# A change to a kernel

A Trainium2 kernel in raw Bass. Each change is traced through the code before it is run; then its result is given, and at the end why.

## The inputs

From the reference program:

~~~python
kernel_name = 'mk_adaln_d1_jaxref_r8_1b7f66'
_drawn_inputs = setup_inputs
def setup_inputs(seed: int=0):
    np.random.seed(seed)
    _w = jnp.asarray
    def _L0_attn_setup():
        import jax, jax.numpy as jnp
        import numpy as np
        B, T, C = (2, 256, 128)
        DIM, H = (128, 16)
        HD = DIM // H
        key = jax.random.key(seed)
        ks = jax.random.split(key, 6)
        s_in = 1.0 / np.sqrt(C)
        s_proj = 1.0 / np.sqrt(DIM)
        return {'x': jax.random.normal(ks[0], (B, T, C), dtype=jnp.float32), 'Wqkv': jax.random.normal(ks[1], (C, 3 * DIM), dtype=jnp.float32) * s_in, 'bqkv': jnp.zeros((3 * DIM,), dtype=jnp.float32), 'r_sigma': jnp.float32(0.1), 'Wproj': jax.random.normal(ks[2], (DIM, C), dtype=jnp.float32) * s_proj, 'bproj': jnp.zeros((C,), dtype=jnp.float32)}
    _L0_attn_in = _L0_attn_setup()
    def _L0_ffn_setup():
        import jax, jax.numpy as jnp
        import numpy as np
        B, T, D_IN, D_OUT = (4, 256, 128, 128)
        N_EXPERTS, N_ACTIVE = (8, 2)
        key = jax.random.key(seed)
        k1, k2, k3, k4, k5 = jax.random.split(key, 5)
        s_in = 1.0 / np.sqrt(D_IN)
        x = jax.random.normal(k1, (B, T, D_IN), dtype=jnp.float32)
        w_router = jax.random.uniform(k2, (N_EXPERTS, D_IN), jnp.float32, -s_in, s_in)
        b_router = jax.random.uniform(k3, (N_EXPERTS,), jnp.float32, -s_in, s_in)
        w_experts = jax.random.uniform(k4, (N_EXPERTS, D_OUT, D_IN), jnp.float32, -s_in, s_in)
        b_experts = jax.random.uniform(k5, (N_EXPERTS, D_OUT), jnp.float32, -s_in, s_in)
        return {'x': x, 'w_router': w_router, 'b_router': b_router, 'w_experts': w_experts, 'b_experts': b_experts}
    _L0_ffn_in = _L0_ffn_setup()
    _L0_c = _w((lambda *s: np.random.randn(*s).astype(np.float32) * 0.05)(16, 128))
    _L0_wmod = _w((lambda *s: np.random.randn(*s).astype(np.float32) * 0.05)(128, 6 * 128) * 128 ** (-0.5))
    _d = {'L0_attn_x': _L0_attn_in['x'], 'L0_attn_Wqkv': _L0_attn_in['Wqkv'], 'L0_attn_bqkv': _L0_attn_in['bqkv'], 'L0_attn_r_sigma': _L0_attn_in['r_sigma'], 'L0_attn_Wproj': _L0_attn_in['Wproj'], 'L0_attn_bproj': _L0_attn_in['bproj'], 'L0_ffn_w_router': _L0_ffn_in['w_router'], 'L0_ffn_b_router': _L0_ffn_in['b_router'], 'L0_ffn_w_experts': _L0_ffn_in['w_experts'], 'L0_ffn_b_experts': _L0_ffn_in['b_experts'], 'L0_c': _L0_c, 'L0_wmod': _L0_wmod}
    _x0 = _d['L0_attn_x']
    _d['L0_attn_x'] = jax.random.normal(jax.random.fold_in(jax.random.key(seed), 1), (16, 256, 128), dtype=_x0.dtype)
    del _x0
    return _d
def setup_inputs(seed=0):
    import zlib
    import numpy as np
    out = dict(_drawn_inputs(seed))
    spreads = {'L0_attn_bqkv': (0.0, 0.1), 'L0_attn_bproj': (0.0, 0.614)}
    factors = {'L0_ffn_b_experts': 8.0}
    for name, (base, spread) in spreads.items():
        noise = np.random.default_rng([zlib.crc32(name.encode()), seed]).standard_normal(out[name].shape)
        drawn = base * np.exp(spread * noise) if base else spread * noise
        out[name] = jnp.asarray(drawn.astype(out[name].dtype))
    for name, factor in factors.items():
        out[name] = (out[name] * factor).astype(out[name].dtype)
    return out
~~~

## The kernel

This version passes the check below. Parts that the changes do not touch are left out, as marked.

~~~python
from contextlib import ExitStack
import concourse.bass as bass
from concourse import mybir
F32 = mybir.dt.float32
F32R = mybir.dt.float32r
U32 = mybir.dt.uint32
ALU = mybir.AluOpType
ACT = mybir.ActivationFunctionType
AX = mybir.AxisListType
LN_EPS = 1e-5
GATE_MIN = 0.25
def adaln_block(nc, x, w_qkv, b_qkv, sigma, w_proj, b_proj, w_router, b_router, w_experts, b_experts, cond, w_mod, out):
    NB, T, C = x.shape
    P = 128
    NT = T // P
    NE = w_router.shape[0]
    HD = 8
    H = C // HD
    R = 4
# ... lines 20 to 22 left out
    NC = 4
    EC = NE // NC
    STEPS = NE * NT
# ... lines 26 to 30 left out
    with ExitStack() as ctx:
        def sb(name, shape, dt=F32):
            return ctx.enter_context(nc.sbuf_tensor(name, shape, dt))
        def sem(name):
            return ctx.enter_context(nc.semaphore(name))
        scores = ctx.enter_context(nc.psum_tensor("scores", [P, R, NT * T], F32))
        att_ps = ctx.enter_context(nc.psum_tensor("att_ps", [P, 512], F32))
        ffn_ps = ctx.enter_context(nc.psum_tensor("ffn_ps", [P, 512], F32))
        mid_ps = ctx.enter_context(nc.psum_tensor("mid_ps", [P, 512], F32))
        qkv_ps = ctx.enter_context(nc.psum_tensor("qkv_ps", [P, 512], F32))
        x_all = sb("x_all", [P, NB, NT * C])
        rb_all = sb("rb_all", [P, NB, 3 * C])
        ident = sb("ident", [P, P])
# ... lines 44 to 67 left out
        shift_col = sb("shift_col", [P, 2, NB])
# ... lines 69 to 82 left out
        xn = sb("xn", [P, 2, NT * C])
        h1 = sb("h1", [P, T])
        qkf = sb("qkf", [P, 2, T])
        sq = sb("sq", [P, 2, T])
        hl = sb("hl", [P, 4, T], F32R)
        norm_hi = sb("norm_hi", [P, T], F32R)
        norm_parts = sb("norm_parts", [P, T], F32R)
        st = sb("st", [P, 2, G, 2 * T], F32R)
        vpad = sb("vpad", [P, 2, NT, H, VH])
        probs = sb("probs", [P, G, R, NT * T])
        o_sb = sb("o_sb", [P, T])
        wg = sb("wg", [P, C])
        x2n = sb("x2n", [P, 2, NT * C])
        h2 = sb("h2", [P, T])
        h2_hi = sb("h2_hi", [P, 2, T], F32R)
        h2_lo = sb("h2_lo", [P, 2, T], F32R)
# ... lines 99 to 103 left out
        mask_t = sb("mask_t", [2 * NE, T], F32R)
# ... lines 105 to 136 left out
        vpad1_ok = sem("vpad1_ok")
# ... lines 138 to 165 left out
        h1_ok = sem("h1_ok")
# ... lines 167 to 175 left out
        v_ok = sem("v_ok")
# ... lines 177 to 181 left out
        o_ok = sem("o_ok")
# ... lines 183 to 185 left out
        x1_ok = sem("x1_ok")
# ... lines 187 to 193 left out
        h2_parts = sem("h2_parts")
# ... lines 195 to 197 left out
        logit_ok = sem("logit_ok")
        top_ok = sem("top_ok")
        topi_ok = sem("topi_ok")
        eq_ok = sem("eq_ok")
        mask_ok = sem("mask_ok")
        m_ps = sem("m_ps")
        m_sb = sem("m_sb")
        b_ps = sem("b_ps")
        acc_init = sem("acc_init")
        f_ps = sem("f_ps")
        acc_step = sem("acc_step")
        gated_ok = sem("gated_ok")
        res_ok = sem("res_ok")
        prod_ok = sem("prod_ok")
        sum_ok = sem("sum_ok")
        bias_sb_ok = sem("bias_sb_ok")
        bias_res = sem("bias_res")
        last_gated = sem("last_gated")
# ... lines 216 to 228 stand in the diff
            return mid_ps if b < NB - 1 else scores[:, 2, :]
        def b_bank(b):
            return mid_ps[:, 0:NT * C] if b < NB - 1 else scores[:, 2, 0:NT * C]
        def norm_tile(b):
            return (slice(0, NN), slice(0, T)) if b == 0 else (slice(0, P), slice(0, P))
        def stacked(b):
            return 16 * (7 * (b // 2 + 1) - (2 if b % 2 == 0 else 0))
        def steps(b, n):
            return STEPS * b + n - (STEPS // 2 if b == NB - 1 else 0)
        hl_f = hl[:, :, :].bitcast(F32)
        st_f = st[:, :, :, :].bitcast(F32)
        np_f = norm_parts[:, :].bitcast(F32)
        block = ctx.enter_context(nc.Block())
        @block.sync
        def _(sp):
# ... lines 244 to 256 left out
            def stack(b):
# ... lines 258 to 268 left out
                if b == 0:
                    sp.dma_start(st_f[11:P:16, par, :, T:2 * T], np_f[NN // 2:NN, :]).then_inc(done, 16)
                else:
                    for t in range(NT):
                        sp.dma_start(st_f[3:P:16, par, :, t * P:(t + 1) * P], np_f[2 * t * ROWS:(2 * t + 1) * ROWS, 0:P]).then_inc(done, 16)
                        sp.dma_start(st_f[11:P:16, par, :, T + t * P:T + (t + 1) * P],
# ... lines 275 to 295 left out
        def _(pool):
            nc.gpsimd.memset(ident[:, :], 0.0).then_inc(ident_z, 1)
            pool.wait_ge(ident_z, 1)
            nc.gpsimd.affine_select(out=ident[:, :], in_=ident[:, :], compare_op=ALU.not_equal, fill=1.0, base=0,
# ... lines 300 to 306 left out
            def preset(par, half):
                nc.gpsimd.tensor_copy(st[:, par, :, half * T:(half + 1) * T],
                                      ones_col[:, half:half + 1].unsqueeze(1).broadcast_to([P, G, T])).then_inc(st_ok[par], 1)
# ... lines 310 to 314 left out
            def normalise(b, par):
                pool.wait_ge(rstd1, b + 1)
                for t in range(NT):
                    i = nc.gpsimd.tensor_scalar(xn[:, par, t * C:(t + 1) * C], x_all[:, b, t * C:(t + 1) * C],
                                                stats[:, 0, par, 3 * t + 1:3 * t + 2], rstd[:, 0, t:t + 1], ALU.subtract, ALU.mult)
                i.then_inc(xn_ok, 1)
            def gate(b):
                par = b % 2
                pool.wait_ge(acc_step, STEPS * (b + 1))
# ... lines 324 to 337 left out
            def step(k):
                par = k % 2
                if has(k + 2) and k != 0:
# ... lines 341 to 343 left out
                    if k == -1:
                        normalise(k + 2, par)
# ... lines 346 to 357 left out
                if has(k + 2) and k >= 0:
                    normalise(k + 2, par)
# ... lines 360 to 363 left out
            def tail():
# ... lines 365 to 368 left out
                nc.gpsimd.tensor_tensor(h2_lo[:, b % 2, :], h2[:, :], h2_hi[:, b % 2, :].bitcast(F32), ALU.subtract).then_inc(h2_parts, 1)
                q = (b - 1) % 2
                pool.wait_ge(acc_step, steps(b - 1, STEPS // 2))
# ... lines 372 to 391 left out
        def _(act):
# ... lines 393 to 397 left out
            nc.scalar.activation(silu_t[:, 0, :], ffn_ps[:, 0:NB], ACT.Exp, scale=-1.0).then_inc(c_exp, 1)
# ... lines 399 to 409 left out
            def norm_high(b):
                act.wait_ge(n_ps, b + 1)
                nc.scalar.copy(norm_hi[norm_tile(b)], qkv_ps[norm_tile(b)]).then_inc(nh_ok, 1)
# ... lines 413 to 416 left out
            def first_norm_rows():
                act.wait_ge(norm_ok, 1)
                nc.scalar.dma_start(st_f[3:P:16, 0, :, 0:T], np_f[0:NN // 2, :]).then_inc(st_in[0], 16)
            def exp(k, g, half):
                n = G * k + g
                act.wait_ge((qk_a, qk_b)[half], n + 1)
                if k > 0:
                    act.wait_ge(pv_done, n - G + 1)
                nc.scalar.activation(probs[:, g, 2 * half:2 * half + 2, :], scores[:, 2 * half:2 * half + 2, :], ACT.Exp,
                                     scale=two_sigma).then_inc((exp_a, exp_b)[half], 1)
            def start_acc(b):
                act.wait_ge(b_ps, b + 1)
                if b >= 2:
                    act.wait_ge(gated_ok, b - 1)
                nc.scalar.copy(acc[:, b % 2, :, :].rearrange("p t c -> p (t c)"), b_bank(b)).then_inc(acc_init, 1)
            def heads_out(b):
                act.wait_ge(pv_done, G * (b + 1))
# ... lines 434 to 452 stand in the diff
                    nc.scalar.mul(sig[:, 1:2], sig[:, 0:1], 2.0).then_inc(sig_ok, 1)
                    first_low_rows()
                    first_norm_rows()
                    act.wait_ge(sig_ok, 1)
                    nc.scalar.reg_load(two_sigma, sig[0:1, 1:2].bitcast(U32))
                    act.wait_ge(ld_be, 32)
# ... lines 459 to 475 stand in the diff
                    exp(k, 3, 1)
                if has(k + 2):
# ... lines 478 to 485 stand in the diff
                mask_rows(b - 1)
                start_acc(b - 1)
                second_norm(b)
                act.wait_ge(h2_ok, NB)
                nc.scalar.copy(h2_hi[:, b % 2, :], h2[:, :]).then_inc(h2_hi_ok, 1)
                for c in (NC - 2, NC - 1):
                    act.wait_ge(f_ps, NC * (b - 1) + c + 1)
                    for e in range(EC):
                        for t in range(NT):
                            i = nc.scalar.mul(prod[:, EC * (c - NC // 2) + e, t, :], f_bank(b - 1, c)[:, (t * EC + e) * C:(t * EC + e + 1) * C],
                                              mask[:, (b - 1) % 2, t, 0, EC * c + e:EC * c + e + 1].bitcast(F32))
                        i.then_inc(prod_ok, 1)
                mask_rows(b)
                act.wait_ge(b_ps, b + 1)
                nc.scalar.copy(last_bias[:, :, :].rearrange("p t c -> p (t c)"), b_bank(b)).then_inc(bias_sb_ok, 1)
# ... lines 501 to 505 left out
        def _(dve):
            v = nc.vector
            def columns():
                v.tensor_reduce(ones_col[:, 0:1], ident[:, 11:P:16], AX.X, ALU.add)
                v.tensor_reduce(ones_col[:, 1:2], ident[:, 3:P:16], AX.X, ALU.add).then_inc(cols_ok, 1)
            def silu():
# ... lines 512 to 516 left out
                v.tensor_tensor(s_t[:, :], ffn_ps[:, 0:NB], silu_t[:, 1, :], ALU.mult).then_inc(c_silu, 1)
            def modulation(n):
                dve.wait_ge((mod_ps, mod2_ps)[n], 1)
                cols = mid_ps[:, 2 * n * NB:2 * (n + 1) * NB].rearrange("p (m b) -> p m b", m=2)
                done = (mod_sb, mod2_sb)[n]
                v.tensor_copy(shift_col[:, n, :], cols[:, 0, :]).then_inc(done, 1)
                v.tensor_scalar(scale_col[:, n, :], cols[:, 1, :], 1.0, float(C) ** 0.5, ALU.add, ALU.mult).then_inc(done, 1)
            def first_normalise():
                dve.wait_ge(rstd1, 1)
                for t in range(NT):
                    i = v.tensor_scalar(xn[:, 0, t * C:(t + 1) * C], x_all[:, 0, t * C:(t + 1) * C],
# ... lines 528 to 534 left out
            def bias_columns():
                dve.wait_ge(ld_bq, 16)
                for a in range(2):
                    i = v.tensor_tensor(bq_pick[:, a, :].rearrange("p (r g d) -> p r g d", r=R, g=G),
                                        ident[:, :].rearrange("p (r d g) -> p r g d", r=R, d=HD),
                                        bq_all[:, a * C:(a + 1) * C].rearrange("p (r g d) -> p r g d", r=R, g=G), ALU.mult)
                i.then_inc(bq_pick_ok, 1)
                v.tensor_reduce(nw_pick[:, :, :], ident[:, :].rearrange("p (r d g) -> p r g d", r=R, d=HD), AX.X, ALU.add).then_inc(nw_pick_ok, 1)
# ... lines 543 to 548 left out
                v.tensor_reduce(lo_col[:, :], ident[:, :].rearrange("p (m i g) -> p i m g", i=2, g=G)[:, 1, :, :], AX.XY, ALU.add, negate=True).then_inc(nw_ok, 1)
                v.tensor_reduce(be_col[:, :], ident[:, NE:2 * NE], AX.X, ALU.add, negate=True).then_inc(nw_ok, 1)
                v.tensor_copy(ident_r[:, :], ident[:, :]).then_inc(ident_r_ok, 1)
            def gate_rows():
                dve.wait_ge(gate_ps, 1)
                gates = scores[0:NB, 1, 0:2 * C].rearrange("b (m c) -> b m c", m=2)
# ... lines 555 to 565 left out
            def expert_weights(half):
                if half == 0:
                    dve.wait_ge(wet_ps, 1)
                    v.tensor_copy(wr_t[:, :], att_ps[:, 2 * C:2 * C + NE]).then_inc(wr_sb_ok, 1)
                    v.tensor_copy(we_t[:, 0:512], ffn_ps[:, :])
                else:
                    v.tensor_copy(we_t[:, 512:2 * 512], mid_ps[:, :]).then_inc(wet_sb, 1)
# ... lines 573 to 577 left out
            def experts(b, c):
                q = b % 2
                bank = f_bank(b, c)
                dve.wait_ge(f_ps, NC * b + c + 1)
                for e in range(EC):
                    for t in range(NT):
                        j = NT * (EC * c + e) + t
                        y = bank[:, (t * EC + e) * C:(t * EC + e + 1) * C]
                        m = mask[:, q, t, 0, EC * c + e:EC * c + e + 1].bitcast(F32)
                        if j < NT and b == NB - 1:
                            dve.wait_ge(gated_ok, b - 1)
                            dve.wait_ge(mask_ok, b + 1)
                            v.tensor_scalar(acc[:, q, t, :], y, m, None, ALU.mult).then_inc(acc_step, 1)
                            continue
                        if j < NT:
                            dve.wait_ge(acc_init, b + 1)
                        else:
                            dve.wait_ge(acc_step, steps(b, j - NT + 1))
                        v.scalar_tensor_tensor(acc[:, q, t, :], y, m, acc[:, q, t, :], ALU.mult, ALU.add).then_inc(acc_step, 1)
            def queries_keys(b):
# ... lines 598 to 600 left out
                v.tensor_tensor(qkf[:, :, :], qkv_ps[:, :].rearrange("p (a n) -> p a n", a=2),
                                bqk_col[:, :].unsqueeze(2).broadcast_to([P, 2, T]), ALU.add).then_inc(qkf_ok, 1)
            def norm_rows(b):
                dve.wait_ge(n_ps, b + 1)
                if b == 0:
                    v.tensor_copy(norm_hi[norm_tile(b)], qkv_ps[norm_tile(b)]).then_inc(nh_ok, 1)
                dve.wait_ge(nh_ok, b + 1)
                if b == 0:
                    dve.wait_ge(nw_ok, 3)
                tile = norm_tile(b)
                v.scalar_tensor_tensor(norm_parts[tile], norm_hi[tile].bitcast(F32), lo_col[tile[0], :], qkv_ps[tile],
                                       ALU.mult, ALU.add).then_inc(norm_ok, 1)
            def values(b):
                dve.wait_ge(v_ps, b + 1)
                if b == 1:
                    dve.wait_ge(vpad1_ok, 1)
                v.tensor_tensor(vpad[:, b % 2, :, :, 0:HD],
                                v_bank(b)[:, 0:NT * C].rearrange("p (t h d) -> p t h d", t=NT, d=HD),
                                bq_all[:, 2 * C:3 * C].rearrange("p (h d) -> p h d", d=HD).unsqueeze(1).broadcast_to([P, NT, H, HD]),
                                ALU.add).then_inc(v_ok, 1)
            def first_residual(b):
                dve.wait_ge(proj_ps, b + 1)
                dve.wait_ge(xp_ok, b + 1)
                v.tensor_tensor(x_all[:, b, :], p_bank(b)[:, 0:NT * C], x_all[:, b, :], ALU.add).then_inc(x1_ok, 1)
                dve.wait_ge(x1_ok, b + 1)
                ln_stats(1, b, b % 2, bn2)
            def normalise(b):
                par = b % 2
                dve.wait_ge(rstd2, b + 1)
                for t in range(NT):
                    i = v.tensor_scalar(x2n[:, par, t * C:(t + 1) * C], x_all[:, b, t * C:(t + 1) * C],
                                        stats[:, 1, par, 3 * t + 1:3 * t + 2], rstd[:, 1, t:t + 1], ALU.subtract, ALU.mult)
                i.then_inc(x2n_ok, 1)
            def split_h2(b):
                par = b % 2
                dve.wait_ge(h2_ok, b + 1)
                v.tensor_copy(h2_hi[:, par, :], h2[:, :]).then_inc(h2_hi_ok, 1)
                dve.wait_ge(h2_hi_ok, b + 1)
                v.tensor_tensor(h2_lo[:, par, :], h2[:, :], h2_hi[:, par, :].bitcast(F32), ALU.subtract).then_inc(h2_parts, 1)
            def choose(b):
                dve.wait_ge(r_ps, b + 1)
                if b == 0:
                    dve.wait_ge(ld_br, 16)
                    dve.wait_ge(slot_ok, 1)
                v.tensor_tensor(logit[:, :, :], mid_ps[:, 0:NT * NE].rearrange("p (t e) -> p t e", t=NT),
                                br_all[:, :].unsqueeze(1).broadcast_to([P, NT, NE]), ALU.add).then_inc(logit_ok, 1)
                dve.wait_ge(logit_ok, b + 1)
                for t in range(NT):
                    i = v.max(top[:, t, :], logit[:, t, :])
                i.then_inc(top_ok, 1)
                dve.wait_ge(top_ok, b + 1)
                for t in range(NT):
                    i = v.max_index(topi[:, t, :], top[:, t, :], logit[:, t, :])
                i.then_inc(topi_ok, 1)
                dve.wait_ge(topi_ok, b + 1)
                v.tensor_tensor(eq[:, :, :, :], slot_e[:, :, :, :], topi[:, :, 0:2].unsqueeze(3).broadcast_to([P, NT, 2, NE]),
                                ALU.is_equal).then_inc(eq_ok, 1)
                dve.wait_ge(eq_ok, b + 1)
                v.tensor_tensor(mask[:, b % 2, :, :, :], eq[:, :, 0:1, :].broadcast_to([P, NT, 2, NE]),
                                eq[:, :, 1:2, :].broadcast_to([P, NT, 2, NE]), ALU.add).then_inc(mask_ok, 1)
            def split_weights():
                dve.wait_ge(wet_sb, 1)
                v.tensor_copy(we_hi[:, :], we_t[:, :]).then_inc(we_hi_ok, 1)
# ... lines 664 to 671 stand in the diff
                    elif k >= 2:
                        dve.wait_ge(ld_xb[k % 2], 16 * (k // 2))
                    ln_stats(0, k + 2, k % 2, bn1)
                if k == -2:
                    silu()
                    first_normalise()
                    modulation(0)
                if k == -1:
                    bias_columns()
                if has(k + 1) and k != 0:
# ... lines 682 to 717 stand in the diff
                first_residual(b)
                experts(b - 1, 0)
                normalise(b)
                experts(b - 1, 1)
                choose(b)
                for c in range(NC):
                    experts(b, c)
                par = b % 2
                dve.wait_ge(acc_step, steps(b, STEPS))
                v.tensor_tensor(acc[:, par, :, :], acc[:, par, :, :], rb_all[:, b, 2 * C:3 * C].unsqueeze(1).broadcast_to([P, NT, C]),
                                ALU.mult).then_inc(last_gated, 1)
                dve.wait_ge(last_gated, 1)
                dve.wait_ge(bias_res, 1)
                v.tensor_tensor(x_all[:, b, :], x_all[:, b, :], acc[:, par, :, :].rearrange("p t c -> p (t c)"), ALU.add).then_inc(res_ok, 1)
            dve.wait_ge(ident_ok, 1)
# ... lines 733 to 738 left out
        def _(pe):
            def warm_up(n):
                for _ in range(n):
                    pe.matmul(scores[:, R - 1, 0:P], ident[:, :], ident[:, :], start=True, stop=True)
            def fill(n):
                pe.wait_ge(wr_sb_ok, 1)
                for _ in range(n):
                    pe.matmul(att_ps[:, 0:P], ident[:, :], ident[:, :], start=True, stop=True)
            def modulation():
                pe.wait_ge(ident_ok, 1)
                warm_up(3)
                pe.wait_ge(ld_c, 16)
                pe.transpose(ffn_ps[:, 0:NB], c_sb[:, :], ident[0:NB, 0:NB]).then_inc(ct_ps, 1)
                warm_up(4)
                pe.wait_ge(c_silu, 1)
                pe.wait_ge(ld_mod, 16)
                for m in range(2):
                    i = pe.matmul(mid_ps[:, m * NB:(m + 1) * NB], w_mod_sb[:, m * C:(m + 1) * C], s_t[:, :], start=True, stop=True)
                i.then_inc(mod_ps, 1)
            def more_modulation():
                pe.wait_ge(ld_gate, 16)
                pe.wait_ge(mod_sb, 2)
                for m in (3, 4):
                    i = pe.matmul(mid_ps[:, (m - 1) * NB:m * NB], w_mod_sb[:, m * C:(m + 1) * C], s_t[:, :], start=True, stop=True)
                i.then_inc(mod2_ps, 1)
                for j, m in enumerate((2, 5)):
                    i = pe.matmul(scores[0:NB, 1, j * C:(j + 1) * C], s_t[:, :], w_mod_sb[:, m * C:(m + 1) * C], start=True, stop=True)
                i.then_inc(gate_ps, 1)
            def expert_weights():
# ... lines 768 to 770 left out
                pe.wait_ge(v_ok, 1)
                for e in range(NE):
                    pe.transpose((ffn_ps, mid_ps)[e // 4][:, (e % 4) * C:(e % 4 + 1) * C], we_sb[:, e, :], ident[:, :])
                pe.transpose(att_ps[:, 2 * C:2 * C + NE], wr_sb[:, :], ident[0:NE, 0:NE]).then_inc(wet_ps, 1)
            def qk_scores(k, g):
                n = G * k + g
                par = k % 2
                if g == 0:
                    pe.wait_ge(st_in[par], stacked(k))
                if n > 0:
                    pe.wait_ge(exp_a, n)
                else:
                    pe.wait_ge(g_step, 4)
                for t in range(NT):
                    for r in range(R):
                        rows = slice(r * ROWS, (r + 1) * ROWS)
                        if t == 0 and r == 2 and n > 0:
                            pe.wait_ge(exp_b, n)
                        i = pe.matmul(scores[:, r, t * T:(t + 1) * T], st[rows, par, g, t * P:(t + 1) * P],
                                      st[rows, par, g, T:2 * T], start=True, stop=True)
                        if t == NT - 1 and r % 2 == 1:
                            i.then_inc((qk_a, qk_b)[r // 2], 1)
            def pv(b, g, halves=range(NT)):
                if 0 in halves:
                    pe.wait_ge(exp_a, G * b + g + 1)
                    pe.wait_ge(exp_b, G * b + g + 1)
                    if g == 0:
# ... lines 798 to 803 stand in the diff
                    for r in range(R):
                        heads = vpad[:, b % 2, t, r * G:(r + 1) * G, :].rearrange("p h w -> p (h w)")
                        i = pe.matmul(att_ps[r * ROWS:(r + 1) * ROWS, 0:T], heads[:, g * ROWS:(g + 1) * ROWS],
                                      probs[:, g, r, t * T:(t + 1) * T], start=(g == 0 and t == 0), stop=(g == G - 1 and t == NT - 1))
                if NT - 1 in halves:
                    i.then_inc(pv_done, 1)
            def strips(n=R):
# ... lines 811 to 816 stand in the diff
                    for m in strips():
                        i = pe.matmul(qkv_ps[m, a * T:(a + 1) * T], wqk_sb[:, a, m], h1[:, :], start=True, stop=True)
                i.then_inc(qk_ps, 1)
            def values(b):
                if b > 0:
                    pe.wait_ge(norm_ok, b + 1)
                for t in range(NT):
                    tokens = h1[:, t * P:(t + 1) * P]
                    for m in strips():
                        i = pe.matmul(v_bank(b)[m, t * C:(t + 1) * C], tokens[:, m], wqkv_sb[:, 2 * C:3 * C], start=True, stop=True)
                i.then_inc(v_ps, 1)
            def norms(b):
                pe.wait_ge(sq_ok, b + 1)
                if b == 0:
                    pe.wait_ge(nw_ok, 3)
                rows, tokens = norm_tile(b)
                n = tokens.stop
                for j in range(rows.stop // ROWS):
                    a, t = j % 2, j // 2
                    i = pe.matmul(qkv_ps[j * ROWS:(j + 1) * ROWS, tokens], nw[:, :, :, :].rearrange("p r i g -> p (r i g)"),
                                  sq[:, a, t * n:(t + 1) * n], start=True, stop=True)
# ... lines 838 to 848 stand in the diff
                pe.wait_ge(wg_ok, b + 1)
# ... lines 850 to 856 stand in the diff
                        i = pe.matmul(p_bank(b)[m, t * C:(t + 1) * C], tokens[:, m], wg[:, :], start=True, stop=True)
# ... lines 858 to 864 stand in the diff
                i.then_inc(x2t_ps, 1)
            def router(b):
                pe.wait_ge(h2_ok, b + 1)
                for t in range(NT):
                    tokens = h2[:, t * P:(t + 1) * P]
                    for m in strips(R if b < NB - 1 else 1):
                        i = pe.matmul(mid_ps[m, t * NE:(t + 1) * NE], tokens[:, m], wr_t[:, :], start=True, stop=True)
                i.then_inc(r_ps, 1)
            def turn_mask(b):
# ... lines 874 to 879 stand in the diff
                i.then_inc(m_ps, 1)
            def expert_bias(b):
                pe.wait_ge(m_sb, b + 1)
                if b == 0:
                    pe.wait_ge(be_ok, 1)
                for t in range(NT):
                    i = pe.matmul(b_bank(b)[:, t * C:(t + 1) * C], mask_t[:, t * P:(t + 1) * P], be_parts[:, :], start=True, stop=True)
                i.then_inc(b_ps, 1)
            def experts(b, c):
                if c == 0:
# ... lines 890 to 905 stand in the diff
                    es = slice(c * EC * C, (c + 1) * EC * C)
                    pe.matmul(dst, hi, we_hi[:, es], start=True, stop=False)
                    pe.matmul(dst, lo, we_hi[:, es], start=False, stop=False)
                    i = pe.matmul(dst, hi, we_lo[:, es], start=False, stop=True)
                i.then_inc(f_ps, 1)
            def start():
                qk_rows(0)
                values(0)
                norms(0)
                more_modulation()
                turn_x(1)
                expert_weights()
            def step(k):
# ... lines 919 to 975 stand in the diff
                experts(b - 1, 1)
                experts(b - 1, 2)
                turn_x2(b)
                experts(b - 1, 3)
                router(b)
                experts(b, 0)
                experts(b, 1)
                turn_mask(b)
                experts(b, 2)
                expert_bias(b)
                experts(b, 3)
            modulation()
            for k in range(-2, NB):
                step(k)
            tail()
# ... lines 991 to 1010 left out
~~~

## The check

Each version is built for the chip and then run in the instruction-level simulator with its race detector on. The run must end, and the outputs must be finite and agree with the reference within bounds. A version can fail by a data race, a semaphore race, a deadlock, NaN or inf, wrong values, a read of memory that it has not written, or a refusal by the build. The simulator fills memory that was never written with NaN and refuses most reads of bytes that still belong to an earlier tile.

## Change 1, to the kernel above

~~~diff
--- before.py
+++ after.py
@@ -216,13 +216,15 @@
         def has(b):
             return 0 <= b < NB
         def f_bank(b, c):
+            if b <= NB - 4:
+                return (qkv_ps, ffn_ps, att_ps if b < NB - 4 else qkv_ps, ffn_ps)[c][:, :]
             if b == NB - 3:
                 return (qkv_ps, ffn_ps)[c % 2][:, :]
             if b == NB - 2:
                 return (qkv_ps[:, :], scores[:, 0, :], scores[:, 1, :], scores[:, 3, :])[c]
-            if b == NB - 1:
-                return (ffn_ps[:, :], att_ps[:, :], qkv_ps[:, :], scores[:, 0, :])[c]
-            return ffn_ps[:, :]
+            return (ffn_ps[:, :], att_ps[:, :], qkv_ps[:, :], scores[:, 0, :])[c]
+        def x_bank(b):
+            return qkv_ps[:, 0:T] if b < 2 else mid_ps[:, T:2 * T]
         def v_bank(b):
             return qkv_ps if b > 0 else ffn_ps
         def p_bank(b):
@@ -434,19 +436,20 @@
                 nc.scalar.copy(o_sb[:, :], att_ps[:, 0:T]).then_inc(o_ok, 1)
             def second_norm(b):
                 act.wait_ge(x2t_ps, b + 1)
+                if b > 0:
+                    act.wait_ge(h2_parts, b)
                 nc.scalar.activation(h2[:, :], mid_ps[:, 0:T], ACT.Identity, bias=shift_col[:, 1, b:b + 1],
                                      scale=scale_col[:, 1, b:b + 1]).then_inc(h2_ok, 1)
             def mask_rows(b):
                 act.wait_ge(m_ps, b + 1)
                 nc.scalar.copy(mask_t[:, :], mid_ps[0:2 * NE, 0:T]).then_inc(m_sb, 1)
             def step(k):
+                last = k == NB - 1
                 if has(k):
                     exp(k, 0, 0)
                     exp(k, 0, 1)
                 if has(k - 1):
                     heads_out(k - 1)
-                if has(k - 2):
-                    mask_rows(k - 2)
                 if k == -1:
                     high_parts(0)
                     act.wait_ge(ld_sig, 16)
@@ -459,17 +462,21 @@
                     nc.scalar.copy(be_hi[:, :], be_sb[:, :]).then_inc(be_hi_ok, 1)
                 if has(k + 1) and k >= 0:
                     high_parts(k + 1)
-                if has(k - 2):
-                    start_acc(k - 2)
                 if has(k):
                     exp(k, 1, 0)
                     exp(k, 1, 1)
                 if has(k + 1) and k >= 0:
                     norm_high(k + 1)
+                if has(k - 2):
+                    mask_rows(k - 2)
+                if last:
+                    start_acc(k - 2)
                 if has(k):
                     exp(k, 2, 0)
                     exp(k, 2, 1)
-                if has(k - 1):
+                if has(k - 2) and not last:
+                    start_acc(k - 2)
+                if last:
                     second_norm(k - 1)
                 if has(k):
                     exp(k, 3, 0)
@@ -478,8 +485,10 @@
                     act.wait_ge(xt_ps, k + 3)
                     if k == -2:
                         act.wait_ge(mod_sb, 2)
-                    nc.scalar.activation(h1[:, :], qkv_ps[:, 0:T], ACT.Identity, bias=shift_col[:, 0, k + 2:k + 3],
+                    nc.scalar.activation(h1[:, :], x_bank(k + 2), ACT.Identity, bias=shift_col[:, 0, k + 2:k + 3],
                                          scale=scale_col[:, 0, k + 2:k + 3]).then_inc(h1_ok, 1)
+                if has(k - 1) and not last:
+                    second_norm(k - 1)
             def tail():
                 b = NB - 1
                 heads_out(b)
@@ -664,8 +673,9 @@
                 dve.wait_ge(we_hi_ok, 1)
                 v.tensor_tensor(we_lo[:, :], we_t[:, :], we_hi[:, :].bitcast(F32), ALU.subtract).then_inc(we_ok, 1)
             def step(k):
+                last = k == NB - 1
                 if has(k - 3):
-                    experts(k - 3, 2)
+                    experts(k - 3, 1)
                 if has(k + 2):
                     if k <= 0:
                         dve.wait_ge((ld_x, ld_x0, ld_x1)[k + 2], 16)
@@ -682,36 +692,41 @@
                     queries_keys(k + 1)
                 if k == -1:
                     first_parts()
-                if has(k - 3):
-                    experts(k - 3, 3)
-                if k == -1:
                     norm_rows(0)
-                if k == NB - 1:
-                    experts(k - 2, 0)
-                if has(k - 1):
-                    first_residual(k - 1)
-                if has(k + 1) and k >= 0:
-                    norm_rows(k + 1)
-                if has(k - 2):
-                    experts(k - 2, 0 if k < NB - 1 else 1)
-                if has(k - 1):
-                    normalise(k - 1)
-                if has(k + 1):
-                    values(k + 1)
-                if k == -1:
+                    values(0)
                     modulation(1)
                     gate_rows()
                     expert_weights(0)
                     queries_keys(1)
                     expert_weights(1)
+                    return
+                if k == -2:
+                    return
+                if has(k - 2):
+                    choose(k - 2)
+                if has(k - 1):
+                    first_residual(k - 1)
+                if has(k - 3):
+                    experts(k - 3, 2)
+                if has(k + 1):
+                    norm_rows(k + 1)
+                if has(k - 1):
+                    normalise(k - 1)
+                if has(k - 2):
+                    split_h2(k - 2)
+                if has(k - 3):
+                    experts(k - 3, 3)
+                if has(k + 1):
+                    values(k + 1)
                 if k == 0:
                     split_weights()
                 if has(k - 2):
-                    experts(k - 2, 1 if k < NB - 1 else 2)
-                if has(k - 1):
+                    experts(k - 2, 0)
+                if last:
+                    experts(k - 2, 1)
                     split_h2(k - 1)
-                if has(k - 1):
                     choose(k - 1)
+                    experts(k - 2, 2)
             def tail():
                 b = NB - 1
                 experts(b - 2, 3)
@@ -798,6 +813,8 @@
                         pe.wait_ge(v_ok, b + 1)
                         if b > 0:
                             pe.wait_ge(o_ok, b)
+                            if 3 <= b < NB - 1:
+                                pe.wait_ge(acc_step, STEPS * (b - 3) + 3 * EC * NT)
                         else:
                             pe.wait_ge(wr_sb_ok, 1)
                 for t in halves:
@@ -811,6 +828,10 @@
                 return [slice(j * (P // n), (j + 1) * (P // n)) for j in range(n)]
             def qk_rows(b):
                 pe.wait_ge(h1_ok, b + 1)
+                if b >= 4:
+                    pe.wait_ge(acc_step, STEPS * (b - 4) + EC * NT)
+                elif b >= 2:
+                    pe.wait_ge(v_ok, b)
                 if b == 0:
                     pe.wait_ge(wqk_ok, 1)
                 for a in range(2):
@@ -838,11 +859,13 @@
                 i.then_inc(n_ps, 1)
             def turn_x(b):
                 pe.wait_ge(xn_ok, b + 1)
-                if b > 0:
+                if b == 1:
                     pe.wait_ge(v_ok, b)
                     pe.wait_ge(norm_ok, b)
-                for t in range(NT):
-                    i = pe.transpose(qkv_ps[:, t * P:(t + 1) * P], xn[:, b % 2, t * C:(t + 1) * C], ident[:, :])
+                elif b > 3:
+                    pe.wait_ge(acc_init, b - 3)
+                for t in range(NT):
+                    i = pe.transpose(x_bank(b)[:, t * P:(t + 1) * P], xn[:, b % 2, t * C:(t + 1) * C], ident[:, :])
                 i.then_inc(xt_ps, 1)
             def project(b):
                 pe.wait_ge(o_ok, b + 1)
@@ -850,7 +873,7 @@
                 if b == 0:
                     pe.wait_ge(wet_sb, 1)
                 elif b < NB - 1:
-                    pe.wait_ge(acc_init, b)
+                    pe.wait_ge(logit_ok, b)
                 for t in range(NT):
                     tokens = o_sb[:, t * P:(t + 1) * P]
                     for m in strips():
@@ -858,7 +881,7 @@
                 i.then_inc(proj_ps, 1)
             def turn_x2(b):
                 pe.wait_ge(x2n_ok, b + 1)
-                if b == NB - 1:
+                if b > 0:
                     pe.wait_ge(acc_init, b)
                 for t in range(NT):
                     i = pe.transpose(mid_ps[:, t * P:(t + 1) * P], x2n[:, b % 2, t * C:(t + 1) * C], ident[:, :])
@@ -874,6 +897,8 @@
                 if b == 0:
                     pe.wait_ge(ident_r_ok, 1)
                 pe.wait_ge(mask_ok, b + 1)
+                if b < NB - 2:
+                    pe.wait_ge(x1_ok, b + 2)
                 for t in range(NT):
                     i = pe.transpose(mid_ps[0:2 * NE, t * P:(t + 1) * P].bitcast(F32R),
                                      mask[:, b % 2, t, :, :].rearrange("p a e -> p (a e)"), ident_r[:, :])
@@ -890,16 +915,19 @@
                     pe.wait_ge(h2_parts, b + 1)
                     if b == 0:
                         pe.wait_ge(we_ok, 1)
-                if b == NB - 3 and c == 0:
-                    pe.wait_ge(v_ok, NB)
-                elif b == NB - 3:
-                    pe.wait_ge(acc_step, steps(b, (c - 1) * EC * NT))
+                if b <= NB - 4 and c == 0:
+                    pe.wait_ge(v_ok, b + 4)
+                elif b <= NB - 4 and c == 2 and b < NB - 4:
+                    pe.wait_ge(o_ok, b + 3)
+                elif b <= NB - 4 and c == 1:
+                    if b > 0:
+                        pe.wait_ge(acc_step, steps(b, 0))
+                elif b <= NB - 3:
+                    pe.wait_ge(acc_step, steps(b, 0 if c == 0 else (c - 1) * EC * NT) if c < 2 else steps(b, (c - 1) * EC * NT))
                 elif b == NB - 2 and c == 0:
                     pe.wait_ge(acc_step, steps(b - 1, 3 * EC * NT))
                 elif b == NB - 1 and c != 1:
                     pe.wait_ge(acc_step, (steps(b - 2, STEPS), 0, steps(b - 1, EC * NT), steps(b - 1, 2 * EC * NT))[c])
-                elif b < NB - 2 and NC * b + c > 0:
-                    pe.wait_ge(acc_step, EC * NT * (NC * b + c))
                 for t in range(NT):
                     dst = f_bank(b, c)[:, t * EC * C:(t + 1) * EC * C]
                     hi, lo = h2_hi[:, b % 2, t * P:(t + 1) * P], h2_lo[:, b % 2, t * P:(t + 1) * P]
@@ -919,57 +947,65 @@
                 if k == -1:
                     start()
                     return
-                if has(k):
-                    qk_scores(k, 0)
+                if k == -2:
+                    turn_x(0)
+                    warm_up(1)
+                    return
+                last = k == NB - 1
+                qk_scores(k, 0)
+                if has(k - 1):
+                    pv(k - 1, 2, (1,))
+                if has(k + 1):
+                    qk_rows(k + 1)
                 if has(k - 1):
                     pv(k - 1, 3)
-                if has(k + 1) and k >= 0:
-                    qk_rows(k + 1)
-                if k == 0:
-                    fill(4)
+                if has(k - 2):
+                    router(k - 2)
+                qk_scores(k, 1)
+                if has(k - 1):
+                    project(k - 1)
+                if has(k + 1):
+                    norms(k + 1)
+                if last:
+                    pv(k, 0)
+                if has(k - 3):
+                    experts(k - 3, 2)
+                    experts(k - 3, 3)
                 if has(k - 2):
                     turn_mask(k - 2)
-                if has(k - 3):
-                    experts(k - 3, 3)
+                if last:
+                    expert_bias(k - 2)
+                qk_scores(k, 2)
+                if not last:
+                    pv(k, 0)
+                if has(k + 1):
+                    values(k + 1)
+                pv(k, 1)
+                if last:
+                    experts(k - 2, 0)
+                    turn_x2(k - 1)
+                if has(k - 2) and not last:
+                    expert_bias(k - 2)
+                qk_scores(k, 3)
+                if last:
+                    pv(k, 2)
+                    experts(k - 2, 1)
+                    router(k - 1)
+                    experts(k - 2, 2)
+                    return
+                pv(k, 2, (0,))
                 if has(k - 2):
-                    expert_bias(k - 2)
-                if k == NB - 1:
                     experts(k - 2, 0)
-                if has(k):
-                    qk_scores(k, 1)
-                    pv(k, 0, (0,))
-                if has(k - 1):
-                    project(k - 1)
-                if has(k + 1) and k >= 0:
-                    norms(k + 1)
-                if has(k - 2):
-                    experts(k - 2, 0 if k < NB - 1 else 1)
-                if has(k):
-                    qk_scores(k, 2)
-                    pv(k, 0, (1,))
-                    pv(k, 1, (0,))
-                if has(k + 1) and k >= 0:
-                    values(k + 1)
-                if has(k - 2):
-                    experts(k - 2, 1 if k < NB - 1 else 2)
+                    experts(k - 2, 1)
                 if has(k - 1):
                     turn_x2(k - 1)
-                if has(k):
-                    qk_scores(k, 3)
-                    pv(k, 1, (1,))
-                    pv(k, 2)
-                if has(k - 1):
-                    router(k - 1)
                 if has(k + 2):
                     turn_x(k + 2)
-                if k == -2:
-                    warm_up(1)
-                if has(k - 2):
-                    experts(k - 2, 2 if k < NB - 1 else 3)
             def tail():
                 b = NB - 1
                 pv(b, 3)
                 project(b)
+                experts(b - 2, 3)
                 turn_mask(b - 1)
                 expert_bias(b - 1)
                 experts(b - 1, 0)
~~~

### Trace

1. Hunks in order.
- Banks: `f_bank` for b<=12 is qkv, ffn, att (qkv at b=12), ffn. New `x_bank` is qkv for b<2, else `mid_ps[:, T:2*T]`.
- ACT: `second_norm` gains an `h2_parts` wait. `mask_rows`, `start_acc` and `second_norm` move later, and h1 reads `x_bank`.
- DVE: the step is reordered, with returns at k=-2 and k=-1.
- PE waits change in `pv`, `qk_rows`, `turn_x`, `project`, `turn_x2`, `turn_mask` and `experts`.
- PE: the step is reordered, `pv(k,2)` is split over two steps, `fill(4)` goes, and `experts(b-2,3)` moves into the tail.
- Constants: NB=16, NT=2, EC=2, NC=4, STEPS=16, G=4.

2. qkv bank, middle k=6. `qk_rows(7)` waits `acc_step >= 16*3+4`, so expert chunk (3,0) has been read. DVE reads `values(6)` before chunk (3,0), so that read is covered too. `norms(7)` follows `sq_ok`, whose producer is left out. `values(7)` waits `norm_ok >= 8`; `norm_rows` itself waits `nh_ok`, so both readers are done. Chunk (4,0) waits `v_ok >= 8`. First trips: `qk_rows(1)` follows `h1_ok >= 2`, which covers the read of `x_bank(1)`; `qk_rows(2)` and `qk_rows(3)` wait `v_ok` 2 and 3. The bank is ordered throughout.

3. ffn bank. Chunk (b,1) waits `acc_step >= 16b`, so (b-1,3) has been read. Chunk (b,3) falls to the `b <= NB - 3` arm and waits `steps(b, 8)`, so (b,1) has been read. At b=0, c=1 no `acc_step` wait exists; `project(0)` already waited `wet_sb`, which follows the ffn copy on the in-order Vector queue.

4. att bank at k=6. Chunk (3,2) waits `o_ok >= 6`, the copy `heads_out(5)`. `pv(6,0)` then waits `acc_step >= 48+12`, so (3,2) has been read. Does the split of `pv(k,2)` let a `start=True` hit att in the middle of the group? Between its halves PE issues chunks (k-2,0) and (k-2,1), `turn_x2`, `turn_x` and `qk_scores(k+1,0)`, none in att. `start` clears only its own bank and quadrants by the Trainium skill's PSUM page, so the partial sum survives.

5. probs under the split. `exp(k,2,*)` waits `pv_done >= 4(k-1)+3`, and that increment now comes with half 1 in step k, before `qk_scores(k,1)`. ACT reaches `exp(k,2)` later, so there is neither a cycle nor an early overwrite. `values(k+1)` on DVE overwrites vpad of k-1 only after `v_ps`, which PE raises after `pv(k-1,3)`.

6. mid bank at k=6.
- `router(4)` waits `h2_ok >= 5`. ACT runs h1(7) before `second_norm(4)`, so both halves of mid have been read.
- `project(5)` waits `logit_ok >= 5`, the read of `router(4)`.
- `turn_mask(4)` waits `x1_ok >= 6`, the read of `project(5)`.
- `expert_bias(4)` waits `m_sb >= 5`.
- `turn_x2(5)` waits `acc_init >= 5`, and `turn_x(8)` the same.

Can ACT read mid's low half while `turn_x(8)` writes the high half? That would be a collision in one bank. ACT first waits `xt_ps >= 9` for h1(8), and only then runs `second_norm(5)`, so no overlap exists.

7. mid at the start. `turn_x(2)` in step 0 has no bank wait, while DVE may still be copying expert weights from mid. PE's earlier `values(1)` waits `norm_ok >= 2`, whose increment DVE issues after `expert_weights(1)`. VectorE is strict FIFO, so the copy is over. In step 1, `qk_rows(2)` waits `h1_ok >= 3` before `project(0)` writes mid. `turn_x(3)` comes after `turn_x2(0)`, whose `x2n_ok` follows the first residual.

8. SBUF reuse. h2: `second_norm(k-1)` waits `h2_parts >= k-1`, and its `x2t_ps` follows `router(k-2)`. h2_hi/lo: `split_h2(k-2)` overwrites the parts of k-4, whose last chunk DVE already awaited through `f_ps` in step k-1. mask: `choose(k-2)` comes after DVE's last reads for k-4. Chunk (k-2,0) waits `acc_init`, a chain back through `b_ps`, `m_sb` and `m_ps` to `mask_ok`. x2n, o_sb, xn and mask_t have later PE increments between reader and writer.

9. Cycle search at middle k. PE is at `project(k-1)`: it needs `logit_ok` from `choose(k-2)`, which needs `r_ps`, issued earlier. DVE is at `first_residual(k-1)`: it needs `proj_ps`. PE then needs `sq_ok` for norms, fed by the earlier `queries_keys`. Chunk (k-3,2) needs `o_ok`, and (k-3,3) needs (k-3,1), first in DVE's step. ACT's `norm_high`, then `mask_rows`, matches PE's norms, then `turn_mask`. `expert_bias` precedes `qk_scores(k,3)`, and `start_acc` follows `exp(k,2)`. `experts(k-2,0)` on PE waits `v_ok >= k+2`, and DVE's `values(k+1)` needs only earlier PE work. No cycle appears among these three engines.

10. Pool: `gate(b)` waits `acc_step >= 16(b+1)`, and DVE's chunk (k-3,3) now comes after `normalise(k-1)`. If Pool ran that gate before the work for `rstd2`, `xp_ok` or `sq_ok` that DVE needs ahead of that chunk, a cycle would arise. The Pool step's order is left out and cannot be judged. The later `start_acc(k-2)` only relaxes its `gated_ok` wait.

11. Last step, k=15. `pv(15,0)` takes att after `o_ok >= 15`; chunk (12,2) therefore uses qkv and waits `steps(12,4)`=196, its (12,0) read. (12,3) waits 200. (13,0) and (13,1) wait 208; (13,2) waits 212. DVE's order (12,1), (12,2), (12,3), (13,0), (13,1), then `split_h2(14)`, `choose(14)`, (13,2) agrees with PE's `f_ps` order. `second_norm(14)` needs `turn_x2(14)`, issued before `qk_scores(15,3)`, and `h2_parts >= 14`. No loop forms.

12. Tail. (13,3) waits `steps(13,8)`; DVE's tail starts with it. (14,0) in qkv waits `steps(13,12)`; (15,0) in ffn waits `steps(13,16)`. `project(15)` uses `scores[:, 2, :]` after `exp(15,3)`. `turn_mask(14)` follows `mask_ok >= 15`, the read of `router(14)`.

13. First trips on DVE. At k=-1 the order of norm_rows(0), values(0), modulation, gates, weights and queries_keys(1) equals the old one. k=-2 had nothing after its first blocks. Removed `fill(4)` carried `wr_sb_ok`, which `pv(0,0)` still waits for.

14. Nothing printed fails. The riskiest new access is `turn_x` into the shared mid bank, closed by `pe.wait_ge(acc_init, b - 3)` and by ACT's order of h1 before `second_norm`. The remaining doubt is the unseen Pool order and a resulting deadlock. The forecast is a pass.

Verdict before the run: it passes the check (chance of passing: 79 in 100).

### Result

The version passed the check.

## Why change 1 passed

A near version failed with a data race:

~~~text
PsumBankConflict: PSUM bank conflict (core 0): PE WRITE(qkv_ps) and the earlier DVE READ(qkv_ps) both use PSUM bank 7, partitions 0-31, and nothing orders them: the earlier instruction is DVE instruction #44 and engine PE is only synchronized with DVE instructions through #43.
Prior Instruction I-1434 : DVE TensorTensor wait:S[vpad1_ok]>=1 out=[dt.float32@vpad_set+1280:[[2560, 128], [40, 32], [1, 8]]] in=[dt.float32@qkv_ps_set:[[512, 128], [1, 256]], dt.float32@bq_all_set+256:[[384, 128], [0, 2], [1, 128]]] op=AluOpType.add  update:S[v_ok]++1
[cut]
~~~

From that version to this one:

~~~diff
--- before.py
+++ after.py
@@ -831,4 +831,6 @@
                 if b >= 4:
                     pe.wait_ge(acc_step, STEPS * (b - 4) + EC * NT)
+                elif b >= 2:
+                    pe.wait_ge(v_ok, b)
                 if b == 0:
                     pe.wait_ge(wqk_ok, 1)
~~~

The weakest place is bank `qkv_ps` at the first trips. `x_bank` sends `turn_x(2)` to `mid_ps`, and `turn_x` keeps `pe.wait_ge(v_ok, b)` for `b == 1` alone. In the kernel before the change, `turn_x(2)` waited for `v_ok` 2 and `norm_ok` 2. That protected the later `qk_rows(2)`.

What now protects it is `elif b >= 2:` with `pe.wait_ge(v_ok, b)` in `qk_rows`. `qk_rows(2)` waits for the second `v_ok`, raised by DVE `values(1)`, and `qk_rows(3)` for the third. From b = 4, `acc_step >= STEPS * (b - 4) + EC * NT` covers the bank, since PE chunk (b-4, 0) already waited for `v_ok >= b`.

The near version lacks that `elif`. Its message names I-1434, DVE #44, the add that waits on `vpad1_ok`, reads `qkv_ps` and increments `v_ok`: `values(1)`. PE was synchronized through #43, likely `norm_rows(1)`, by way of the `norm_ok` wait in PE `values(1)`. The PE write is not identified; it is likely `qk_rows(2)`, since the next printed PE wait for `v_ok` 2 is in `pv(1, 0)`, issued later.

The rule is from the message and the Trainium skill's PSUM page: two engines on one bank and quadrant must be ordered. What the near version would do on a chip was not run.

The trace in hindsight. The forecast was right. Step 2 decided it: "`qk_rows(2)` and `qk_rows(3)` wait `v_ok` 2 and 3" is exactly the line the near version lacks, though step 14 ranked the shared `mid_ps` bank as riskier.

Step 10 claims more than the printed lines show in "only relaxes its `gated_ok` wait": `gate(b)` waits for `acc_step >= 16(b+1)`, and the same step has chunk (k-3, 3) coming later on DVE, so the increment behind `gated_ok` moves later as well. The net slack is not shown by printed lines.

Step 10 also left the Pool order open, and step 2 the producer of `sq_ok`, both in left-out lines. The pass settles that the simulator met neither a deadlock nor a race there.

To carry over. When a change moves a transpose to another PSUM bank and drops its waits, list the later writers of the old bank that relied on those waits, and check the first trips separately where the replacement wait starts only at a later index.
